# A change to a kernel

A Trainium2 kernel in raw Bass. Each change is traced through the code before it is run; then its result is given, and at the end why.

## The inputs

From the reference program:

~~~python
kernel_name = 'mk_decoder_postln_d2_seqx_r8_77da6e'
~~~

The reference program's inputs, by name, type and shape:

~~~text
x: float32 [32, 64, 512]
ctx_4096: float32 [32, 64, 512]
L0_attn_Wq: float32 [512, 512]
L0_attn_Wk: float32 [512, 128]
L0_attn_Wv: float32 [512, 128]
L0_attn_Wo: float32 [512, 512]
L0_xattn_Wq: float32 [64, 64]
L0_xattn_bq: float32 [64]
L0_xattn_Wk: float32 [64, 64]
L0_xattn_bk: float32 [64]
L0_xattn_Wv: float32 [64, 64]
L0_xattn_bv: float32 [64]
L0_xattn_Wo: float32 [64, 64]
L0_xattn_bo: float32 [64]
L0_ffn_w_gate: float32 [1376, 512]
L0_ffn_w_up: float32 [1376, 512]
L0_ffn_w_down: float32 [512, 1376]
L1_attn_Wq: float32 [4096, 512]
L1_attn_Wk_down: float32 [256, 512]
L1_attn_Wv_down: float32 [256, 512]
L1_attn_Wk_up: float32 [1024, 256]
L1_attn_Wv_up: float32 [1024, 256]
L1_attn_Wo: float32 [512, 4096]
L1_xattn_Wq: float32 [512, 64]
L1_xattn_Wk: float32 [512, 64]
L1_xattn_Wv: float32 [512, 64]
L1_xattn_Wo: float32 [64, 512]
L1_xattn_bo: float32 [64]
L1_xattn_g: float32 [1, 64, 1]
L1_ffn_gate_qweight: int32 [64, 1376]
L1_ffn_gate_scales: float16 [4, 1376]
L1_ffn_gate_zeros: int32 [4, 172]
L1_ffn_up_qweight: int32 [64, 1376]
L1_ffn_up_scales: float16 [4, 1376]
L1_ffn_up_zeros: int32 [4, 172]
L1_ffn_down_qweight: int32 [172, 512]
L1_ffn_down_scales: float16 [11, 512]
L1_ffn_down_zeros: int32 [11, 64]
~~~

## The kernel

This version passes the check below. Parts that the changes do not touch are left out, as marked.

~~~python
from contextlib import ExitStack
import numpy as np
import concourse.bass as bass
from concourse import mybir
ALU = mybir.AluOpType
ACT = mybir.ActivationFunctionType
AX = mybir.AxisListType
F32 = mybir.dt.float32
F16 = mybir.dt.float16
I32 = mybir.dt.int32
RMAX = bass.bass_isa.ReduceOp.max
P = 128
B, S, D = 32, 64, 512
ROWS = B * S
NT = ROWS // P
DC = D // P
# ... lines 17 to 29 left out
    def sb(self, name, shape, dt=F32):
        return self.stack.enter_context(self.nc.sbuf_tensor(f"{self.name}_{name}", shape, dt))
    def ps(self, name, shape):
        return self.stack.enter_context(self.nc.psum_tensor(f"{self.name}_{name}", shape, F32))
    def sem(self, name):
        self.sems.append(self.nc.alloc_semaphore(f"{self.name}_{name}"))
        return self.sems[-1]
    def block(self):
        return self.nc.Block()
def wait_apart(eng, sem, turn, held):
    eng.wait_ge(sem, turn)
    eng.sem_inc(held, 1)
# ... lines 42 to 53 left out
        self.held = s.sem("held")
# ... lines 55 to 86 left out
def attention0(nc, x_in, x_out, wq, wk, wv, wo, k):
    NH, HD, NKV = 32, 16, 8
    NQK = (NH + NKV) * HD
    with Scope(nc, "a0") as s:
# ... lines 91 to 152 left out
        with s.block() as block:
# ... lines 154 to 283 left out
            def _(act):
# ... lines 285 to 296 left out
                def values(turn):
                    act.wait_ge(v_held, turn)
                    for b in range(2):
                        for e in range(2):
                            ins = nc.scalar.copy(vpair[64 * e:64 * e + 64, b, :, e, :], v_hold[64 * b:64 * b + 64, :, :])
# ... lines 302 to 339 left out
            def _(dve):
                def rotate(turn):
# ... lines 342 to 345 left out
                    for e in range(2):
                        ins = nc.vector.tensor_tensor(rot_b[:, :, e::2], src[:, :, 1 - e::2],
# ... lines 348 to 351 left out
                def pairs(turn):
                    dve.wait_ge(k_turned, turn)
                    for a in range(DC):
                        for b in range(2):
                            ins = nc.vector.tensor_tensor(
# ... lines 357 to 360 left out
                def softmax_a(turn):
                    dve.wait_ge(scores_ready, turn)
                    for j in range(4):
                        for a in range(DC):
                            h = 8 * a + 2 * j
                            ins = nc.vector.tensor_tensor(sc[:, h:h + 2, :], ps_s[:, j, a, :, :],
# ... lines 367 to 413 left out
            def _(pool):
                def copies(turn):
                    pool.wait_ge(rot_ready, turn)
                    nc.gpsimd.tensor_tensor(krep[:, :, :, :],
                                            rot_a[:, NH:NH + NKV, :].unsqueeze(2).broadcast_to([P, NKV, 4, HD]),
                                            rot_b[:, NH:NH + NKV, :].unsqueeze(2).broadcast_to([P, NKV, 4, HD]),
                                            ALU.add).then_inc(krep_ready, 1)
                pool.wait_ge(consts, N_CONST)
                for t in range(1, 4):
                    copies(t)
                with pool.Fori(2, NT - 1) as t:
                    norm.root(pool, t - 1, m_half)
                    copies(t + 2)
                norm.root(pool, NT - 2, m_half)
                norm.root(pool, NT - 1, m_half)
                norm.root(pool, NT, m_half)
MAGIC = 12582912.0
QMAX = 65535.0
class Quant:
    SCALE, INV, LO, HI = range(4)
    def __init__(self, s, keep, name, parts):
        self.ends = s.sb(f"{name}_ends", [P, 2, parts])
# ... lines 436 to 439 left out
        self.step = s.sem(f"{name}_step")
    def get(self, n):
        return self.par[:, n:n + 1]
    def vector(self, nc, dve):
        step, t = self.step, self.tmp
# ... lines 445 to 465 left out
def cross0(nc, x_in, ctx, x_out, w, k, xq):
# ... lines 467 to 473 left out
    with Scope(nc, "c0") as s:
# ... lines 475 to 530 left out
        with s.block() as block:
            @block.sync
            def _(sp):
                for dst, src in ((ident[:, :], k["ident"]), (heads[:, :], k["heads"]), (m_half[:, :], k["m_half"]),
                                 (wts[:, :, :], w["wts"]), (bias[:, :], w["bias"])):
                    sp.dma_start(dst, src).then_inc(consts, 16)
# ... lines 537 to 634 left out
            def _(act):
# ... lines 636 to 645 left out
                def exps(turn, n):
                    act.wait_ge(centred, turn + 1)
                    act.wait_ge(wide_ready, turn * 4)
                    nc.scalar.activation(pr[:, :, :, :], dots[:, :, :, :], ACT.Exp, scale=HD ** -0.5).then_inc(exp_ready, 1)
# ... lines 650 to 671 left out
            def _(dve):
                def product(turn, p):
# ... lines 674 to 681 left out
                    nc.vector.tensor_tensor(prod_v[:, m % RV, :], q[:, :], kp[:, p:p + D], ALU.mult).then_inc(prod_v_ready, 1)
# ... lines 683 to 690 left out
                def softmax_b(turn):
                    dve.wait_ge(exp_ready, turn)
                    nc.vector.tensor_reduce(sm[:, :, :], pr[:, :, :, :].rearrange("p t w h -> p t h w"), AX.X,
                                            ALU.add).then_inc(sum_ready, 1)
                    dve.wait_ge(sum_ready, turn)
                    nc.vector.reciprocal(rs[:, :, :], sm[:, :, :]).then_inc(inv_ready, 1)
# ... lines 697 to 700 left out
                def value(turn, n, p):
                    dve.wait_ge(spread, (turn + 1) * W + p + 1)
                    dve.wait_ge(added, ((turn - 1) * SUMS + p // SUM) * ADDS + max(p % SUM, 1))
                    nc.vector.tensor_tensor(pv[:, p % SUM, :], ps_e[:, p % 2, :], vp[:, n, p:p + D], ALU.mult).then_inc(pv_ready, 1)
# ... lines 705 to 709 left out
                def ends(turn):
                    nc.vector.tensor_reduce(xq.ends[:, 0, bass.ds(turn - 1, 1)], norm.xn[:, :], AX.X, ALU.max)
                    nc.vector.tensor_reduce(xq.ends[:, 1, bass.ds(turn - 1, 1)], norm.xn[:, :], AX.X, ALU.min, negate=True
                                            ).then_inc(ends_ready, 1)
                def turn_of(t, n, before=True, soft=True, scored=True):
# ... lines 715 to 720 left out
                    for p in range(W):
# ... lines 722 to 728 left out
                        if p == 5 and before:
                            norm.normed(dve, t - 1)
                            ends(t - 1)
                        if p == 7 and soft:
                            softmax_b(t + 1)
                nc.vector.memset(xq.ends[:, :, :], 0.0)
                nc.vector.memset(kp[:, :], 0.0)
                nc.vector.memset(vp[:, :, :], 0.0).then_inc(padded, 1)
                dve.sem_inc(norm.stored, 16)
                dve.sem_inc(norm.y_ready, 1)
                dve.sem_inc(centred, 1)
                dve.sem_inc(dots_ready, 1)
                dve.sem_inc(v_ready, 1)
                dve.sem_inc(wide_ready, 4)
                dve.sem_inc(spread, 2 * W)
                dve.sem_inc(pv_ready, 2 * W)
                dve.sem_inc(added, ADDS)
                dve.sem_inc(sum_used, SUMS)
# ... lines 747 to 763 left out
                ends(NT)
# ... lines 765 to 767 left out
                dve.wait_ge(xq.step, Quant.DONE)
            @block.gpsimd
            def _(pool):
                def product(turn, m):
# ... lines 772 to 777 left out
                    nc.gpsimd.tensor_tensor(prod_p[:, m % RP, :], q[:, :], kp[:, p:p + D], ALU.mult).then_inc(prod_p_ready, 1)
                def add(turn, p):
# ... lines 780 to 786 left out
                    nc.gpsimd.tensor_tensor(summed[:, m, :], a, pv[:, e, :], ALU.add).then_inc(added, 1)
                def turn_of(t, before=True, scored=True):
                    for p in range(W):
                        if scored and p % 4 == 0:
                            product(t + 2, p // 4)
                        if p % SUM:
                            add(t, p)
# ... lines 794 to 808 left out
INTER = 1376
IT = (INTER + P - 1) // P
LAST = INTER - (IT - 1) * P
NG = ROWS // D
def tile_rows(it):
    return LAST if it == IT - 1 else P
def ffn0(nc, x_in, x_out, w_gate, w_up, w_down, up_scratch, k, xq):
    with Scope(nc, "f0") as s:
# ... lines 817 to 820 left out
        gq, uq, sq, oq = (Quant(s, s, n, NG * IT) for n in ("gate", "up", "silu", "prod"))
        with Scope(nc, "f0w") as sw:
            wgu = sw.sb("wgu", [P, 2, DC, INTER])
            quantise_weights(nc, w_gate, w_up, w_down, k, ident, m_half, inner, wgu, wd, (gq, uq, sq, oq))
            gate_up(nc, x_in, up_scratch, ident, xq, wgu, inner, gq, uq, sq)
        product(nc, up_scratch, inner, uq, sq, oq)
        down0(nc, x_in, x_out, inner, wd, oq, m_half)
def quantise_weights(nc, w_gate, w_up, w_down, k, ident, m_half, inner, wgu, wd, quants):
    BLK = 32
    with Scope(nc, "f0q") as s:
        nat = s.sb("nat", [P, 2, INTER])
# ... lines 832 to 838 stand in the diff
        nat_in = [s.sem(f"nat_loaded{n}") for n in range(2)]
        step = s.sem("step")
        nat_used = s.sem("nat_used")
        rounded = s.sem("rounded")
        turned = s.sem("turned")
        kept = s.sem("kept")
        zeroed = s.sem("zeroed")
        GU, DN = IT, DC
        STEPS = 5
        with s.block() as block:
            @block.sync
            def _(sp):
                sp.dma_start(ident[:, :], k["ident"]).then_inc(consts, 16)
                sp.dma_start(m_half[:, :], k["m_half"]).then_inc(consts, 16)
                def load(n, r0, rows_, turn, down=False):
                    if down:
                        sp.dma_start(nat[0:rows_, n, :], w_down[r0:r0 + rows_, :] if isinstance(r0, int) else
                                     w_down[bass.ds(r0, rows_), :]).then_inc(nat_in[n], 16)
                    else:
                        for m, src in enumerate((w_gate, w_up)):
                            sp.dma_start(nat[0:rows_, n, m * D:m * D + D], src[bass.ds(r0, rows_), :]
                                         ).then_inc(nat_in[n], 16)
                load(0, 0, P, 1)
                load(1, P, P, 2)
                with sp.Fori(0, GU // 2 - 1) as j:
                    for n in range(2):
                        sp.wait_ge(nat_used, 2 * j + n + 1)
                        load(n, (2 * j + n + 2) * P, P, 0)
                sp.wait_ge(nat_used, GU - 2)
                load(0, (IT - 1) * P, LAST, GU)
                for d in range(DN):
                    sp.wait_ge(nat_used, GU - 1 + d)
                    load((GU + d) % 2, d * P, P, 0, down=True)
            def piece_counts(t):
# ... lines 873 to 879 stand in the diff
                    flat = rnd[0:rows_, n, 0:width]
# ... lines 881 to 890 stand in the diff
                    dve.wait_ge(turned, turn)
                    nc.vector.tensor_tensor(dst, src, inv[0:rows_, 0:nbk].unsqueeze(2).broadcast_to([rows_, nbk, BLK]),
                                            ALU.mult).then_inc(nat_used, 1)
                    dve.wait_ge(nat_used, turn)
# ... lines 895 to 903 stand in the diff
                dve.sem_inc(turned, 2)
# ... lines 905 to 928 stand in the diff
                        mm = pe.transpose(ps[0:r, n, it * P:(it + 1) * P], rnd[:, n, it * P:it * P + r], ident[:, :])
                    mm.then_inc(turned, 1)
                pe.wait_ge(consts, 32)
                with pe.Fori(0, GU // 2) as j:
                    for n in range(2):
                        gate_up_piece(n, P, 2 * j + n + 1)
                gate_up_piece(0, LAST, GU)
                for t in range(GU, GU + DN):
                    down_piece(t % 2, t + 1)
            @block.scalar
            def _(act):
                def gate_up_piece(n, r0, rows_, turn):
                    act.wait_ge(turned, turn + 2)
                    nc.scalar.copy(wgu[:, :, :, bass.ds(r0, rows_)].rearrange("p m c r -> p (m c) r"),
                                   ps[:, n, 0:2 * DC * P].rearrange("p (c r) -> p c r", r=P)[:, :, 0:rows_]).then_inc(kept, 1)
                act.sem_inc(kept, 2)
                with act.Fori(0, GU // 2) as j:
                    for n in range(2):
                        gate_up_piece(n, (2 * j + n) * P, P, 2 * j + n + 1)
                gate_up_piece(0, (IT - 1) * P, LAST, GU)
                for d in range(DN):
                    t = GU + d
                    act.wait_ge(turned, t + 3)
                    nc.scalar.copy(wd[:, 0:IT - 1, d * P:(d + 1) * P],
                                   ps[:, t % 2, 0:(IT - 1) * P].rearrange("p (i r) -> p i r", r=P))
                    nc.scalar.copy(wd[0:LAST, IT - 1, d * P:(d + 1) * P],
                                   ps[0:LAST, t % 2, (IT - 1) * P:IT * P]).then_inc(kept, 1)
                act.wait_ge(kept, GU + DN + 2)
def gate_up(nc, x_in, up_scratch, ident, xq, wgu, inner, gq, uq, sq):
# ... lines 958 to 965 stand in the diff
        ps_t = s.ps("ps_t", [P, 2, DC, P])
        ps_w = s.ps("ps_w", [P, 4, D])
        x_loaded = [s.sem(f"x_loaded{n}") for n in range(2)]
        x_step = s.sem("x_step")
        x_read = s.sem("x_read")
        x_rounded = s.sem("x_rounded")
        x_turned = s.sem("x_turned")
        xqT_ready = s.sem("xqT_ready")
        gate_done = s.sem("gate_done")
        gate_kept = s.sem("gate_kept")
        gate_ends = s.sem("gate_ends")
        up_done = s.sem("up_done")
        up_kept = s.sem("up_kept")
        up_ends = s.sem("up_ends")
        up_stored = [s.sem(f"up_stored{n}") for n in range(RU)]
        g_step = s.sem("g_step")
        g_ready = s.sem("g_ready")
# ... lines 983 to 988 stand in the diff
            def _(sp):
                for n in range(2):
                    sp.dma_start(xg[:, n, :], rows(x_in, n)).then_inc(x_loaded[n], 16)
                with sp.Fori(0, NT // 2 - 1) as j:
                    for n in range(2):
                        sp.wait_ge(x_read, 2 * j + n + 1)
                        sp.dma_start(xg[:, n, :], rows(x_in, 2 * j + n + 2)).then_inc(x_loaded[n], 16)
                with sp.Fori(0, NG) as g:
                    for it in range(IT):
                        r = tile_rows(it)
                        sp.wait_ge(up_kept, g * IT + it + 3)
                        sp.dma_start(up_scratch[it, 0:r, bass.ds(g * D, D)], up[0:r, it % RU, :]).then_inc(up_stored[it % RU], 16)
                for n in range(RU):
                    sp.wait_ge(up_stored[n], 16 * (NG * len(range(n, IT, RU)) + 1))
            @block.tensor
            def _(pe):
                with pe.Fori(0, NT // 2) as j:
                    for n in range(2):
# ... lines 1007 to 1009 left out
                        for c in range(DC):
                            mm = pe.transpose(ps_t[:, n, c, :], xr[:, n, c * P:(c + 1) * P], ident[:, :])
                        mm.then_inc(x_turned, 1)
                pe.wait_ge(xqT_ready, NT + 2)
                for m, done, kept in ((0, gate_done, gate_kept), (1, up_done, up_kept)):
                    with pe.Fori(0, NG) as g:
                        for it in range(IT):
                            r = tile_rows(it)
                            bank = 2 * m + it % 2
                            pe.wait_ge(kept, g * IT + it + (2 if it == 0 else 1))
                            for c in range(DC):
                                mm = pe.matmul(ps_w[0:r, bank, :], wgu[:, m, c, it * P:it * P + r],
                                               xqT[:, c, bass.ds(g * D, D)], start=c == 0, stop=c == DC - 1)
                            mm.then_inc(done, 1)
            @block.scalar
            def _(act):
                act.sem_inc(xqT_ready, 2)
                with act.Fori(0, NT // 2) as j:
                    for n in range(2):
                        turn = 2 * j + n + 1
                        act.wait_ge(x_turned, turn + 2)
                        nc.scalar.copy(xqT[:, :, bass.ds((turn - 1) * P, P)], ps_t[:, n, :, :]).then_inc(xqT_ready, 1)
                with act.Fori(0, NG) as g:
                    for it in range(IT):
                        r = tile_rows(it)
                        act.wait_ge(gate_done, g * IT + it + 1)
                        nc.scalar.copy(inner[0:r, it, bass.ds(g * D, D)], ps_w[0:r, it % 2, :]).then_inc(gate_kept, 1)
                with act.Fori(0, NG) as g:
                    for it in range(IT):
                        r = tile_rows(it)
                        u = g * IT + it
                        act.wait_ge(up_done, u + 1)
                        act.wait_ge(up_ends, u + 1 + (it < RU - 1))
                        act.wait_ge(up_stored[it % RU], 16 * (g * len(range(it % RU, IT, RU)) + it // RU + 1))
                        nc.scalar.copy(up[0:r, it % RU, :], ps_w[0:r, 2 + it % 2, :]).then_inc(up_kept, 1)
                        act.wait_ge(g_ready, u + 1)
                        act.wait_ge(silu_ready, u + 1 + (it == 0))
                        nc.scalar.activation(th[0:r, it % 2, :], inner[0:r, it, bass.ds(g * D, D)], ACT.Tanh,
                                             scale=0.5).then_inc(th_ready, 1)
            @block.vector
            def _(dve):
                with dve.Fori(0, NT // 2) as j:
                    for n in range(2):
# ... lines 1053 to 1055 left out
                        nc.vector.tensor_scalar(xr[:, n, :], xg[:, n, :], xq.get(1), MAGIC, ALU.mult, ALU.add).then_inc(x_read, 1)
                        dve.wait_ge(x_read, turn)
                        nc.vector.tensor_scalar(xr[:, n, :], xr[:, n, :], xq.get(2), xq.get(3), ALU.max, ALU.min).then_inc(x_step, 1)
                        dve.wait_ge(x_step, turn)
                        nc.vector.tensor_scalar(xr[:, n, :], xr[:, n, :], MAGIC, xq.get(0), ALU.subtract, ALU.mult
                                                ).then_inc(x_rounded, 1)
                with dve.Fori(0, NG) as g:
                    for it in range(IT):
                        r = tile_rows(it)
                        u = g * IT + it
                        dve.wait_ge(gate_kept, u + 3)
                        part = inner[0:r, it, bass.ds(g * D, D)]
                        nc.vector.tensor_reduce(gq.ends[0:r, 0, bass.ds(u, 1)], part, AX.X, ALU.max)
                        nc.vector.tensor_reduce(gq.ends[0:r, 1, bass.ds(u, 1)], part, AX.X, ALU.min, negate=True).then_inc(gate_ends, 1)
                dve.wait_ge(gate_ends, N)
# ... lines 1071 to 1108 stand in the diff
                dve.wait_ge(sq.step, Quant.DONE)
            @block.gpsimd
            def _(pool):
                pool.sem_inc(x_turned, 2)
                pool.sem_inc(gate_kept, 2)
                pool.sem_inc(up_kept, 2)
                pool.sem_inc(up_ends, RU)
                pool.sem_inc(silu_ready, 2)
# ... lines 1117 to 1122 stand in the diff
    C = 1024
    PER = ROWS // C
    with Scope(nc, "f0p") as s:
        up = s.sb("up", [P, 2, PER, C])
        up_in = [s.sem(f"up_in{n}") for n in range(2)]
        up_read = s.sem("up_read")
        u_step = s.sem("u_step")
        held = s.sem("held")
        u_ready = s.sem("u_ready")
        g_step = s.sem("g_step")
        ends = s.sem("ends")
        done = s.sem("done")
        with s.block() as block:
            @block.sync
            def _(sp):
                def load(n, it, r):
                    sp.dma_start(up[0:r, n, :, :].rearrange("p h c -> p (h c)"),
                                 up_scratch[bass.ds(it, 1), 0:r, :].rearrange("o p c -> (o p) c")).then_inc(up_in[n], 16)
                load(0, 0, P)
                load(1, 1, P)
                with sp.Fori(0, (IT - 1) // 2 - 1) as j:
                    for n in range(2):
                        sp.wait_ge(done, PER * (2 * j + n + 1))
                        load(n, 2 * j + n + 2, P)
                sp.wait_ge(done, PER * (IT - 2))
                load(0, IT - 1, LAST)
            def each(loop_engine, body):
                with loop_engine.Fori(0, (IT - 1) // 2) as j:
                    for n in range(2):
                        for h in range(PER):
                            body(n, 2 * j + n, P, h, (2 * j + n) * PER + h, j + 1)
                for h in range(PER):
                    body(0, IT - 1, LAST, h, (IT - 1) * PER + h, (IT - 1) // 2 + 1)
            @block.gpsimd
            def _(pool):
                def body(n, it, r, h, u, loads):
                    part = up[0:r, n, h, :]
                    wait_apart(pool, up_in[n], loads * 16, held)
                    nc.gpsimd.tensor_scalar(part, part, uq.get(1)[0:r], MAGIC, ALU.mult, ALU.add).then_inc(u_step, 1)
                    wait_apart(pool, u_step, 2 * u + 1, held)
                    nc.gpsimd.tensor_scalar(part, part, uq.get(3)[0:r], uq.get(2)[0:r], ALU.min, ALU.max).then_inc(u_step, 1)
                    wait_apart(pool, u_step, 2 * u + 2, held)
                    nc.gpsimd.tensor_scalar(part, part, -MAGIC, uq.get(0)[0:r], ALU.add, ALU.mult).then_inc(u_ready, 1)
                each(pool, body)
                pool.wait_ge(held, 3 * IT * PER)
                oq.pool(nc, pool)
            @block.vector
            def _(dve):
                def body(n, it, r, h, u, loads):
                    part = inner[0:r, bass.ds(it, 1), h * C:(h + 1) * C].rearrange("p o c -> p (o c)")
                    nc.vector.tensor_scalar(part, part, sq.get(1)[0:r], MAGIC, ALU.mult, ALU.add).then_inc(g_step, 1)
                    dve.wait_ge(g_step, 3 * u + 1)
                    nc.vector.tensor_scalar(part, part, sq.get(2)[0:r], sq.get(3)[0:r], ALU.max, ALU.min).then_inc(g_step, 1)
                    dve.wait_ge(g_step, 3 * u + 2)
                    nc.vector.tensor_scalar(part, part, MAGIC, sq.get(0)[0:r], ALU.subtract, ALU.mult).then_inc(g_step, 1)
                    dve.wait_ge(g_step, 3 * u + 3)
                    dve.wait_ge(u_ready, u + 1)
                    nc.vector.tensor_tensor(part, part, up[0:r, n, h, :], ALU.mult).then_inc(done, 1)
                    dve.wait_ge(done, u + 1)
                    nc.vector.tensor_reduce(oq.ends[0:r, 0, bass.ds(u, 1)], part, AX.X, ALU.max)
                    nc.vector.tensor_reduce(oq.ends[0:r, 1, bass.ds(u, 1)], part, AX.X, ALU.min, negate=True).then_inc(ends, 1)
                each(dve, body)
                dve.wait_ge(ends, IT * PER)
                oq.vector(nc, dve)
                dve.wait_ge(oq.step, Quant.DONE)
def down0(nc, x_in, x_out, inner, wd, oq, m_half):
    with Scope(nc, "f0d") as s:
        xres = s.sb("xres", [P, D])
        o = s.sb("o", [P, 2, IT, P])
        norm = Norm(nc, s, ahead=2)
        ps_y = s.ps("ps_y", [P, 2, D])
        xres_in = s.sem("xres_in")
        o_step = s.sem("o_step")
        o_ready = s.sem("o_ready")
        y_done = s.sem("y_done")
        with s.block() as block:
            @block.sync
            def _(sp):
                sp.dma_start(xres[:, :], rows(x_in, 0)).then_inc(xres_in, 16)
                with sp.Fori(0, NT - 1) as i:
                    sp.wait_ge(norm.y_ready, i + 3)
                    sp.dma_start(xres[:, :], rows(x_in, i + 1)).then_inc(xres_in, 16)
                    norm.store(sp, x_out, i, i + 1)
                norm.store(sp, x_out, NT - 1, NT)
                sp.wait_ge(norm.stored, 16 * (NT + 1))
            @block.tensor
            def _(pe):
                with pe.Fori(0, NT // 2) as j:
                    for n in range(2):
                        turn = 2 * j + n + 1
                        pe.wait_ge(o_ready, turn)
                        pe.wait_ge(norm.y_ready, turn)
                        for it in range(IT):
                            r = tile_rows(it)
                            mm = pe.matmul(ps_y[:, n, :], o[0:r, n, it, :], wd[0:r, it, :], start=it == 0, stop=it == IT - 1)
                        mm.then_inc(y_done, 1)
            @block.vector
            def _(dve):
                def round_(turn, n):
                    part = inner[:, :, bass.ds((turn - 1) * P, P)]
                    dve.wait_ge(y_done, turn)
                    nc.vector.tensor_scalar(o[:, n, :, :], part, oq.get(1), MAGIC, ALU.mult, ALU.add).then_inc(o_step, 1)
                    dve.wait_ge(o_step, 2 * turn - 1)
                    nc.vector.tensor_scalar(o[:, n, :, :], o[:, n, :, :], oq.get(2), oq.get(3), ALU.max, ALU.min).then_inc(o_step, 1)
                    dve.wait_ge(o_step, 2 * turn)
                    nc.vector.tensor_scalar(o[:, n, :, :], o[:, n, :, :], MAGIC, oq.get(0), ALU.subtract, ALU.mult
                                            ).then_inc(o_ready, 1)
                def finish(turn, n):
                    dve.wait_ge(xres_in, turn * 16)
                    dve.wait_ge(y_done, turn + 2)
                    nc.vector.tensor_tensor(norm.y[:, :], ps_y[:, n, :], xres[:, :], ALU.add).then_inc(norm.y_ready, 1)
                    norm.vector(dve, turn)
                dve.sem_inc(norm.stored, 16)
                dve.sem_inc(y_done, 2)
                dve.sem_inc(norm.y_ready, 2)
# ... lines 1238 to 1248 left out
            def _(pool):
                with pool.Fori(0, NT) as i:
                    norm.root(pool, i + 1, m_half)
# ... lines 1252 to 1265 left out
def latents(nc, x_in, w, lat_scratch, k, ident, weights, loaded):
    with Scope(nc, "l1") as s:
# ... lines 1268 to 1282 left out
        def move(copy, t, n):
            kv = t // 2
            for quad in range(4):
                h = 4 * (t % 2) + quad
                for j in range(8):
                    to = 32 * (2 * (j % 2) + kv)
                    ins = copy(
                        lat[to:to + 32, n, j // 2, :].rearrange("p (b h m) -> p b h m", h=8, m=8)[:, :, h, :],
                        ps_c[32 * quad:32 * quad + 32, t, :].rearrange("p (b m j) -> p b m j", m=8, j=8)[:, :, :, j])
            return ins
        with s.block() as block:
            @block.sync
            def _(sp):
                sp.dma_start(ident[:, :], k["ident"]).then_inc(small_in, 16)
                sp.dma_start(wdn[:, :, :], w["down"].rearrange("(c p) n -> p c n", p=P)).then_inc(small_in, 16)
                def load(g):
                    sp.dma_start(xt[:, :, :], x_in[bass.ds(g * D, D), :].rearrange("(t p) n -> p t n", p=P)).then_inc(xt_in, 16)
                load(0)
                sp.dma_start(wku[:, :, :], w["k_up"].rearrange("(c p) n -> p c n", p=P)).then_inc(loaded[0], 16)
                sp.dma_start(wvu[:, :, :], w["v_up"].rearrange("(c p) n -> p c n", p=P)).then_inc(loaded[0], 16)
                for c in range(DC):
                    sp.dma_start(wq[:, c, :], w["q"][c * P:(c + 1) * P, :]).then_inc(loaded[0], 16)
                for c in range(4):
                    sp.dma_start(wo[:, 8 * c:8 * c + 8, :], w["o"].rearrange("(h p) n -> p h n", p=P)[:, 8 * c:8 * c + 8, :]
                                 ).then_inc(loaded[1], 16)
# ... lines 1308 to 1314 left out
                for n in range(2):
                    sp.wait_ge(stored[n], 16 * NG // 2)
            @block.tensor
            def _(pe):
                pe.wait_ge(small_in, 32)
                with pe.Fori(0, NG) as g:
                    pe.wait_ge(xt_in, 16 * g + 16)
                    for t in range(4):
                        pe.wait_ge(xT_ready, 4 * g + t + 1)
                        for c in range(DC):
                            mm = pe.transpose(ps_t[:, t % 2, c, :], xt[:, t, c * P:(c + 1) * P], ident[:, :])
                        mm.then_inc(x_turned, 1)
                    pe.wait_ge(xT_ready, 4 * g + 6)
                    pe.wait_ge(moved_act, g)
                    pe.wait_ge(moved_dve, g)
                    for t in range(4):
                        for c in range(DC):
                            mm = pe.matmul(ps_c[:, t, :], wdn[:, c, t * P:(t + 1) * P], xT[:, c, :],
                                           start=c == 0, stop=c == DC - 1)
                        mm.then_inc(c_done, 1)
            @block.scalar
            def _(act):
                act.sem_inc(xT_ready, 2)
                for g in range(NG):
                    for t in range(4):
                        act.wait_ge(x_turned, 4 * g + t + 1)
                        act.wait_ge(c_done, 4 * g)
                        nc.scalar.copy(xT[:, :, t * P:(t + 1) * P], ps_t[:, t % 2, :, :]).then_inc(xT_ready, 1)
                    if g >= 2:
                        act.wait_ge(stored[g % 2], 16 * (g // 2))
                    for t in (0, 2):
                        act.wait_ge(c_done, 4 * g + t + 1)
                        ins = move(nc.scalar.copy, t, g % 2)
                    ins.then_inc(moved_act, 1)
            @block.vector
            def _(dve):
                for g in range(NG):
                    if g >= 2:
                        dve.wait_ge(stored[g % 2], 16 * (g // 2))
                    for t in (1, 3):
                        dve.wait_ge(c_done, 4 * g + t + 1)
                        ins = move(nc.vector.tensor_copy, t, g % 2)
                    ins.then_inc(moved_dve, 1)
def attend1(nc, x_in, x_out, lat_scratch, k, ident, weights, loaded):
    G, R = NKV1, NH1 // NKV1
    BB = STEP // S
    USES = 2 + 4 + 3 * G
    with Scope(nc, "m1") as s:
# ... lines 1363 to 1404 left out
        with s.block() as block:
            @block.sync
            def _(sp):
# ... lines 1408 to 1417 left out
                with sp.Fori(0, NS - 1) as i:
                    sp.wait_ge(w_done, i * USES + USES)
                    sp.dma_start(xt[:, :, :], pair(x_in, i + 1)).then_inc(xt_in, 16)
                    sp.dma_start(lat[:, :, :], lat_scratch[:, :, bass.ds((i + 1) * STEP, STEP)]).then_inc(lat_in, 16)
# ... lines 1422 to 1497 left out
            def _(act):
                act.sem_inc(w_kept, 2)
                with act.Fori(0, NS) as i:
# ... lines 1501 to 1517 left out
                    for g in range(G):
# ... lines 1519 to 1527 left out
                        for e in range(2):
                            ins = nc.scalar.copy(aT[:, :, e::2, :].rearrange("p r t q -> p t r q"),
# ... lines 1530 to 1563 left out
            def _(pool):
                pool.wait_ge(consts, 32)
                with pool.Fori(0, NT) as i:
                    norm.root(pool, i + 1, m_half)
def cross1(nc, x_in, ctx, x_out, w, k):
    NP2 = 4
    NB = D // P
    with Scope(nc, "c1") as s:
# ... lines 1572 to 1597 left out
        sq = s.sb("sq", [P, D])
# ... lines 1599 to 1642 left out
        scaled = s.sem("scaled")
        CONSTS = (("ident", ident), ("m_half", m_half), ("same_head", same_head), ("seqs", seqs), ("m_half8", m_half8))
        N_CONST = 16 * (len(CONSTS) + 3)
        with s.block() as block:
# ... lines 1647 to 1727 left out
            def _(act):
                act.wait_ge(consts, N_CONST)
                with act.Fori(0, NT) as i:
                    for b in range(2):
# ... lines 1732 to 1735 left out
                        for n in range(NP2):
                            act.wait_ge(kmx_ready, 4 * seq + n + 1)
                            nc.scalar.activation(ek[:, n, :], ps_w[:, n, :], ACT.Exp, bias=kmx[:, n:n + 1],
                                                 accum_out=ksm[:, n:n + 1]).then_inc(ek_ready, 1)
# ... lines 1740 to 1755 left out
            def _(dve):
# ... lines 1757 to 1760 left out
                with dve.Fori(0, NT) as i:
                    for b in range(2):
# ... lines 1763 to 1780 left out
                        for n in range(NB):
                            part = qs[:, n, :].rearrange("p (h d) -> p h d", h=8)
# ... lines 1783 to 1808 left out
            def _(pool):
                pool.wait_ge(consts, N_CONST)
                with pool.Fori(0, NT) as i:
                    pool.wait_ge(nn_ready, i + 1)
                    nc.gpsimd.tensor_tensor(rn[:, :], nn[:, :], m_half8[:, :], ALU.pow).then_inc(rn_ready, 1)
                    norm.root(pool, i + 1, m_half)
# ... lines 1815 to 1823 left out
def unpack(nc, w, k, ident, m_half, weights):
    with Scope(nc, "f1u") as s:
# ... lines 1826 to 1829 left out
        scale = s.sb("scale", [P, 2, IT * D], F16)
# ... lines 1831 to 1835 left out
        done = s.sem("done")
        mats = (("gate", DC, INTER), ("up", DC, INTER), ("down", IT, D))
        LOADS = (4, 4, 6)
        with s.block() as block:
            @block.sync
            def _(sp):
                sp.dma_start(ident[:, :], k["ident"]).then_inc(consts, 16)
                sp.dma_start(m_half[:, :], k["m_half"]).then_inc(consts, 16)
                sp.dma_start(nibble[:, :], k["nibble"]).then_inc(consts, 16)
                for i, (name, kt, n) in enumerate(mats):
                    b = i % 2
                    if i >= 2:
                        sp.wait_ge(done, i - 1)
                    qw = w[f"{name}_q"]
                    for t in range(kt):
                        r = min(P // 8, qw.shape[0] - t * P // 8)
                        src = qw[t * P // 8:t * P // 8 + r, :].unsqueeze(1).broadcast_to([r, 8, n])
                        sp.dma_start(q[0:8 * r, b, t * n:(t + 1) * n], src).then_inc(w_in[b], 16)
                    zs = w[f"{name}_z"].rearrange("g n -> (g n)").unsqueeze(0).broadcast_to([P, kt * n // 8])
                    sp.dma_start(zeros[:, b, 0:kt * n // 8], zs).then_inc(w_in[b], 16)
                    ss = w[f"{name}_s"].rearrange("g n -> (g n)").unsqueeze(0).broadcast_to([P, kt * n])
                    sp.dma_start(scale[:, b, 0:kt * n], ss).then_inc(w_in[b], 16)
            @block.vector
            def _(dve):
                dve.wait_ge(consts, 48)
                count = [0, 0]
                for i, (name, kt, n) in enumerate(mats):
# ... lines 1863 to 1877 left out
                    dst = weights[i]
# ... lines 1879 to 1888 left out
def swiglu(nc, x_in, out, ident, m_half, wg, wu, wd):
    with Scope(nc, "f1m") as s:
# ... lines 1891 to 1893 left out
        th = s.sb("th", [P, 2, D])
# ... lines 1895 to 1908 left out
        th_ready = s.sem("th_ready")
# ... lines 1910 to 1915 left out
            def _(sp):
                def group(g):
                    return x_in[bass.ds(g * D, D), :].rearrange("(t p) n -> p t n", p=P)
                sp.dma_start(xt[:, :, :], group(0)).then_inc(xt_in, 16)
                sp.dma_start(xres[:, :, :], group(0)).then_inc(xres_in, 16)
                with sp.Fori(0, NG - 1) as g:
                    sp.wait_ge(x_turned, 4 * g + 4)
                    sp.dma_start(xt[:, :, :], group(g + 1)).then_inc(xt_in, 16)
                    for t in range(4):
                        norm.store(sp, out, 4 * g + t, 4 * g + t + 1)
                    sp.dma_start(xres[:, :, :], group(g + 1)).then_inc(xres_in, 16)
                for t in range(4):
                    norm.store(sp, out, 4 * (NG - 1) + t, 4 * (NG - 1) + t + 1)
                sp.wait_ge(norm.stored, 16 * (NT + 1))
# ... lines 1930 to 1962 left out
            def _(act):
                act.sem_inc(xT_ready, 2)
                act.sem_inc(y_kept, 2)
                with act.Fori(0, NG) as g:
                    for t in range(4):
                        act.wait_ge(x_turned, 4 * g + t + 1)
                        nc.scalar.copy(xT[:, :, t * P:(t + 1) * P], ps_t[:, t % 2, :, :]).then_inc(xT_ready, 1)
                    for it in range(IT):
                        r = tile_rows(it)
                        act.wait_ge(g_done, g * IT + it + 1)
                        nc.scalar.activation(th[0:r, it % 2, :], ps_g[0:r, it % 2, :], ACT.Tanh, scale=0.5).then_inc(th_ready, 1)
                    for t in range(4):
                        act.wait_ge(y_done, 4 * g + t + 1)
                        act.wait_ge(norm.y_ready, 4 * g + t + 1)
                        nc.scalar.copy(y16[:, t % 2, :], ps_y[:, t % 2, :]).then_inc(y_kept, 1)
# ... lines 1978 to 2003 left out
            def _(pool):
                with pool.Fori(0, NT) as i:
                    norm.root(pool, i + 1, m_half)
# ... lines 2007 to 2051 left out
def kernel(**inputs):
# ... lines 2053 to 2077 left out
    both = lambda a: np.concatenate([a, a], 0)
# ... lines 2079 to 2090 left out
~~~

## The check

Each version is built for the chip and then run in the instruction-level simulator with its race detector on. The run must end, and the outputs must be finite and agree with the reference within bounds. A version can fail by a data race, a semaphore race, a deadlock, NaN or inf, wrong values, a read of memory that it has not written, or a refusal by the build. The simulator fills memory that was never written with NaN and refuses most reads of bytes that still belong to an earlier tile.

## Change 1, to the kernel above

~~~diff
--- before.py
+++ after.py
@@ -832,7 +832,7 @@
         rnd = s.sb("rnd", [P, 2, INTER])
         nb = 2 * DC * P // BLK
         big = s.sb("big", [P, 64])
-        scale = s.sb("scale", [P, 64])
+        scale = s.sb("scale", [P, 2, 64])
         inv = s.sb("inv", [P, 64])
         ps = s.ps("ps", [P, 2, 3 * D])
         consts = s.sem("consts")
@@ -873,7 +873,7 @@
                 return sum(16 * (2 if u < GU else 1) for u in range(t % 2, t + 1, 2))
             @block.vector
             def _(dve):
-                def piece(n, rows_, width, base, loaded):
+                def piece(n, rows_, width, base, loaded, turn):
                     nbk = width // BLK
                     src = nat[0:rows_, n, 0:width].rearrange("p (b e) -> p b e", e=BLK)
                     dst = rnd[0:rows_, n, 0:width].rearrange("p (b e) -> p b e", e=BLK)
@@ -881,10 +881,11 @@
                     dve.wait_ge(nat_in[n], loaded)
                     nc.vector.tensor_reduce(big[0:rows_, 0:nbk], src, AX.X, ALU.max, apply_absolute_value=True).then_inc(step, 1)
                     dve.wait_ge(step, base + 1)
-                    nc.vector.tensor_scalar(scale[0:rows_, 0:nbk], big[0:rows_, 0:nbk], 1.0 / 7.0, 1e-12, ALU.mult,
+                    dve.wait_ge(rounded, turn + 1)
+                    nc.vector.tensor_scalar(scale[0:rows_, n, 0:nbk], big[0:rows_, 0:nbk], 1.0 / 7.0, 1e-12, ALU.mult,
                                             ALU.max).then_inc(step, 1)
                     dve.wait_ge(step, base + 2)
-                    nc.vector.reciprocal(inv[0:rows_, 0:nbk], scale[0:rows_, 0:nbk]).then_inc(step, 1)
+                    nc.vector.reciprocal(inv[0:rows_, 0:nbk], scale[0:rows_, n, 0:nbk]).then_inc(step, 1)
                     dve.wait_ge(step, base + 3)
                     return src, dst, flat, nbk
                 def rest(n, rows_, base, turn, src, dst, flat, nbk):
@@ -895,9 +896,6 @@
                     nc.vector.tensor_scalar(flat, flat, MAGIC, MAGIC + 7.0, ALU.add, ALU.min).then_inc(step, 1)
                     dve.wait_ge(step, base + 4)
                     nc.vector.tensor_scalar(flat, flat, MAGIC - 8.0, MAGIC, ALU.max, ALU.subtract).then_inc(step, 1)
-                    dve.wait_ge(step, base + 5)
-                    nc.vector.tensor_tensor(dst, dst, scale[0:rows_, 0:nbk].unsqueeze(2).broadcast_to([rows_, nbk, BLK]),
-                                            ALU.mult).then_inc(rounded, 1)
                 for q in quants:
                     nc.vector.memset(q.ends[:, :, :], 0.0)
                 nc.vector.memset(inner[96:P, IT - 1, :], 0.0).then_inc(zeroed, 1)
@@ -905,24 +903,38 @@
                 with dve.Fori(0, GU // 2) as j:
                     for n in range(2):
                         base = (2 * j + n) * STEPS
-                        a = piece(n, P, 2 * D, base, 32 * j + 32)
+                        a = piece(n, P, 2 * D, base, 32 * j + 32, 2 * j + n + 1)
                         rest(n, P, base, 2 * j + n + 1, *a)
                 for t in range(GU - 1, GU + DN):
                     r, width = (LAST, 2 * D) if t < GU else (P, INTER)
-                    a = piece(t % 2, r, width, t * STEPS, piece_counts(t))
+                    a = piece(t % 2, r, width, t * STEPS, piece_counts(t), t + 1)
                     rest(t % 2, r, t * STEPS, t + 1, *a)
                 dve.wait_ge(zeroed, 1)
+            @block.gpsimd
+            def _(pool):
+                def scaled(n, rows_, width, turn):
+                    nbk = width // BLK
+                    part = rnd[0:rows_, n, 0:width].rearrange("p (b e) -> p b e", e=BLK)
+                    pool.wait_ge(step, turn * STEPS)
+                    nc.gpsimd.tensor_tensor(part, part, scale[0:rows_, n, 0:nbk].unsqueeze(2).broadcast_to([rows_, nbk, BLK]),
+                                            ALU.mult).then_inc(rounded, 1)
+                pool.sem_inc(rounded, 2)
+                with pool.Fori(0, GU // 2) as j:
+                    for n in range(2):
+                        scaled(n, P, 2 * D, 2 * j + n + 1)
+                for t in range(GU - 1, GU + DN):
+                    scaled(t % 2, *((LAST, 2 * D) if t < GU else (P, INTER)), t + 1)
             @block.tensor
             def _(pe):
                 def gate_up_piece(n, rows_, turn):
-                    pe.wait_ge(rounded, turn)
+                    pe.wait_ge(rounded, turn + 2)
                     pe.wait_ge(kept, turn)
                     for c in range(2 * DC):
                         mm = pe.transpose(ps[:, n, c * P:c * P + rows_], rnd[0:rows_, n, c * P:(c + 1) * P],
                                           ident[0:rows_, 0:rows_])
                     mm.then_inc(turned, 1)
                 def down_piece(n, turn):
-                    pe.wait_ge(rounded, turn)
+                    pe.wait_ge(rounded, turn + 2)
                     pe.wait_ge(kept, turn)
                     for it in range(IT):
                         r = tile_rows(it)
@@ -958,8 +970,9 @@
     SIG = 65536.0
     RU = 4
     with Scope(nc, "f0g") as s:
-        xg = s.sb("xg", [P, 2, D])
-        xr = s.sb("xr", [P, 2, D])
+        work = s.sb("work", [P, 4, D])
+        xg, xr = work[:, 0:2, :], work[:, 2:4, :]
+        junk = work[:, 2:4, :]
         xqT = s.sb("xqT", [P, DC, ROWS])
         up = s.sb("up", [P, RU, D])
         th = s.sb("th", [P, 2, D])
@@ -983,6 +996,9 @@
         th_ready = s.sem("th_ready")
         silu_ready = s.sem("silu_ready")
         silu_ends = s.sem("silu_ends")
+        sig_step = s.sem("sig_step")
+        sig_ready = s.sem("sig_ready")
+        held = s.sem("held")
         N = NG * IT
         with s.block() as block:
             @block.sync
@@ -1071,38 +1087,38 @@
                 gq.vector(nc, dve)
                 dve.wait_ge(gq.step, Quant.DONE)
                 with dve.Fori(0, NG) as g:
+                    def ends(q, part, r, u, after):
+                        for m in range(2):
+                            ins = nc.vector.tensor_scalar(junk[0:r, m, :], part, 1.0 - 2.0 * m, 0.0, ALU.mult, ALU.max,
+                                                          accum_out=q.ends[0:r, m, bass.ds(u, 1)])
+                        ins.then_inc(after, 1)
                     def first(it):
                         r = tile_rows(it)
                         u = g * IT + it
                         part = inner[0:r, it, bass.ds(g * D, D)]
                         nc.vector.tensor_scalar(part, part, gq.get(1)[0:r], MAGIC, ALU.mult, ALU.add).then_inc(g_step, 1)
-                        dve.wait_ge(g_step, 5 * u + 1)
+                        dve.wait_ge(g_step, 2 * u + 1)
                         nc.vector.tensor_scalar(part, part, gq.get(2)[0:r], gq.get(3)[0:r], ALU.max, ALU.min).then_inc(g_step, 1)
-                        dve.wait_ge(g_step, 5 * u + 2)
+                        dve.wait_ge(g_step, 2 * u + 2)
                         nc.vector.tensor_scalar(part, part, MAGIC, gq.get(0)[0:r], ALU.subtract, ALU.mult).then_inc(g_ready, 1)
-                        dve.wait_ge(g_ready, u + 1)
-                        dve.wait_ge(up_kept, u + 3)
-                        nc.vector.tensor_reduce(uq.ends[0:r, 0, bass.ds(u, 1)], up[0:r, it % RU, :], AX.X, ALU.max)
-                        nc.vector.tensor_reduce(uq.ends[0:r, 1, bass.ds(u, 1)], up[0:r, it % RU, :], AX.X, ALU.min,
-                                                negate=True).then_inc(up_ends, 1)
                     def second(it):
                         r = tile_rows(it)
                         u = g * IT + it
                         part = inner[0:r, it, bass.ds(g * D, D)]
-                        t = th[0:r, it % 2, :]
-                        dve.wait_ge(th_ready, u + 1)
-                        nc.vector.tensor_scalar(t, t, SIG / 2, SIG / 2 + MAGIC, ALU.mult, ALU.add).then_inc(g_step, 1)
-                        dve.wait_ge(g_step, 5 * u + 3)
-                        nc.vector.tensor_scalar(t, t, MAGIC + QMAX, MAGIC, ALU.min, ALU.subtract).then_inc(g_step, 1)
-                        dve.wait_ge(g_step, 5 * u + 4)
-                        nc.vector.scalar_tensor_tensor(part, t, 1.0 / SIG, part, ALU.mult, ALU.mult).then_inc(silu_ready, 1)
+                        dve.wait_ge(up_kept, u + 3)
+                        ends(uq, up[0:r, it % RU, :], r, u, up_ends)
+                        dve.wait_ge(sig_ready, u + 1)
+                        nc.vector.scalar_tensor_tensor(part, th[0:r, it % 2, :], 1.0 / SIG, part, ALU.mult, ALU.mult
+                                                       ).then_inc(silu_ready, 1)
                         dve.wait_ge(silu_ready, u + 3)
-                        nc.vector.tensor_reduce(sq.ends[0:r, 0, bass.ds(u, 1)], part, AX.X, ALU.max)
-                        nc.vector.tensor_reduce(sq.ends[0:r, 1, bass.ds(u, 1)], part, AX.X, ALU.min, negate=True).then_inc(g_step, 1)
-                    for it in range(IT):
+                        ends(sq, part, r, u, silu_ends)
+                    first(0)
+                    for it in range(1, IT):
                         first(it)
-                        second(it)
-                dve.wait_ge(g_step, 5 * N)
+                        second(it - 1)
+                    second(IT - 1)
+                dve.wait_ge(up_ends, RU + N)
+                dve.wait_ge(silu_ends, N)
                 uq.vector(nc, dve)
                 sq.vector(nc, dve)
                 dve.wait_ge(uq.step, Quant.DONE)
@@ -1117,6 +1133,16 @@
                 for n in range(RU):
                     pool.sem_inc(up_stored[n], 16)
                 gq.pool(nc, pool)
+                with pool.Fori(0, NG) as g:
+                    for it in range(IT):
+                        r = tile_rows(it)
+                        u = g * IT + it
+                        t = th[0:r, it % 2, :]
+                        wait_apart(pool, th_ready, u + 1, held)
+                        nc.gpsimd.tensor_scalar(t, t, SIG / 2, SIG / 2 + MAGIC, ALU.mult, ALU.add).then_inc(sig_step, 1)
+                        wait_apart(pool, sig_step, u + 1, held)
+                        nc.gpsimd.tensor_scalar(t, t, MAGIC + QMAX, -MAGIC, ALU.min, ALU.add).then_inc(sig_ready, 1)
+                pool.wait_ge(held, 2 * N)
                 uq.pool(nc, pool)
                 sq.pool(nc, pool)
 def product(nc, up_scratch, inner, uq, sq, oq):
~~~

### Trace

1. Hunks in order.
   - `scale` becomes `[P, 2, 64]`, 256 bytes more per partition.
   - `piece` takes `turn` and waits on `rounded`. The final multiply leaves DVE.
   - A Pool stream `scaled` reads `scale[n]`, rewrites `rnd[n]` and increments `rounded`, which it seeds with 2. PE waits become `turn + 2`.
   - `xg`, `xr` and `junk` become views of `work`.
   - `sig_step`, `sig_ready` and `held` are added.
   - DVE runs `first`/`second` with skewed order. `ends` uses `tensor_scalar` with `accum_out`.
   - Pool takes the two sigmoid rounding steps on `th`.

2. Does `step` still count five per piece? The reduce, the scale and the reciprocal give base+1 to base+3, and the two `flat` operations give base+4 and base+5. The `inv` multiply increments `nat_used`. So turn 1 ends at 5, turn 2 at 10 and turn 15 at 75. Pool waits `turn * STEPS`: 5, 10, ..., 75. DVE may already issue the next reduce, whose increment is the sixth. Increments come from one strict-FIFO engine, so the value 5 still means the fifth operation finished.

3. `scale[n]` reuse. Turn t writes it after `dve.wait_ge(rounded, turn + 1)`. With the seed 2, turn 1 needs 2 (the seed) and turn 2 needs 3 (Pool piece 1). Turn 11 needs 12, so ten Pool pieces are done, and turn 15 needs 16. The last reader of slot n was turn t-2, which is covered with one to spare. Could that extra strictness lock? Pool piece t-1 needs `step` at 5(t-1), which DVE reached before turn t and which waits for nothing from turn t. No cycle forms.

4. `rnd[n]`. DVE overwrites at turn t after `turned >= turn`, seeded with 2, so PE has finished t-2. PE waited `rounded >= (t-2)+2`, so Pool had finished t-2 as well. PE turn 1 needs 3, turn 11 needs 13, turn 15 needs 17; the total is 2+15 = 17. The tail matches: `range(GU - 1, GU + DN)` gives t=10 to 14, the first with slot 0, 96 rows and width 1024, the others with 128 rows and width 1376. The 1376 case has nbk=43, inside 64. Each Pool instruction reads the partitions that its own core owns, so the warning about different Q7 cores does not bite.

5. The removed `step, base + 5` wait guarded only the moved multiply. `big` is rewritten by the next reduce after its reader passed base+2, and `inv` after its reader was waited through `nat_used`. At the block's end PE consumes the last `rounded`, and ACT waits `kept` at GU+DN+2, so no Pool access trails behind.

6. The `work` views. The bytes are unchanged: 4*512*4 = 8192 against 2*4096. `junk` shares bytes with `xr`. Can a PE transpose still be reading `xr` when `ends` first writes? DVE passed `gate_kept >= u + 3` earlier. That comes from an ACT copy after `gate_done`, from a matmul which follows all the transposes in PE order, and MATMULs complete in program order. It closes there.

7. `first`: `g_step` goes up by two per u, with waits 2u+1 and 2u+2. At u=0 these are 1 and 2, at u=20 they are 41 and 42, at u=43 they are 87 and 88. The third operation increments `g_ready`. DVE's own wait on `g_ready` is gone; does `second` read `part` unsafely? `second` waits `sig_ready >= u+1`, which Pool gives after `th_ready >= u+1`, which ACT gives after `g_ready >= u+1`. The producer is thus complete, and ACT's read of `inner` is complete before the in-place write.

8. Trips of the skewed order. At g=0 DVE runs first(0), first(1), second(0). ACT copies up 0 with `up_ends` at its seed of 4, and tanh 0 needs `g_ready` 1 and `silu_ready` 2, the seed. tanh 1 needs `silu_ready` 2. tanh 2 needs 3, hence second(0), and first(2) follows second(0). second(0) needs only tanh 0. Middle, u=5: tanh needs `silu_ready` 6, so second(3) is done, and DVE then does first(5), second(4). Boundary, u=11: tanh needs `silu_ready` 13, so second(10) is done, since `th` slot 0 was last used by it=10. DVE runs second(10), then first(0) of g=1. Last, u=43: `silu_ready` 44, second(41). None of these waits for a later DVE operation.

9. `up` slots. For it=0,1,2 of a later group the slot was used three earlier, and the wait is `up_ends >= u+2`, which with seed 4 means ends u-3 are done. DVE reaches that before needing copy u. For it≥4, u+1 covers u-4. At it=3 the previous user is seven earlier. Moving `ends(uq)` into `second` delays the increment but creates no cycle, because second(u-3) depends on copy and tanh u-3 only.

10. Pool on `th`. The first operation waits `th_ready` u+1, the second waits `sig_step` u+1, one increment each. `held` gains 2 per u, 88 in total, equal to `2 * N`. The operands are SBUF fp32, legal on Pool. `MAGIC + QMAX` = 12648447 is below 2^24, and adding `-MAGIC` equals the old subtraction. ACT rewrites the slot only after `silu_ready`, which follows DVE's read.

11. `ends` values. With factors 1 and -1, `ALU.max` against 0 gives max(x,0) and max(-x,0). Does a floor of zero change the parameters? Every `ends` buffer is zeroed, and partitions 96 to 127 of the last tile are never written, so a maximum over the whole buffer already includes 0. This relies on the accumulator folding with `op1`; the Trainium skill does not say which operation it uses. The choice of scalar 0 with max is consistent with that reading, while a sum would give wrong values.

12. `junk` rewrites. second(9) and second(10) are adjacent with no `first` between, so `ends(sq)` of 9 is followed by `ends(uq)` of 10 on the same bytes. Both are DVE writes from one strict-FIFO pipeline, nobody reads `junk`, and the skill's stale case concerns a read after a write. Within one call the two m values use different halves of `junk`, and the two accumulator columns also differ. Final waits: `up_ends` 4+44 = 48 matches `RU + N`, and `silu_ends` has no visible seed and reaches 44. Both precede `uq.vector` and `sq.vector`.

13. Weighing. No count or slot reuse fails. The remaining risk is the `accum_out` fold and its register-held column, then the unread overlapping writes to `junk`. The riskiest new access is Pool's in-place `rnd[n]` and `scale[n]` use, closed by `pool.wait_ge(step, turn * STEPS)` and `dve.wait_ge(rounded, turn + 1)`. The forecast is a pass.

Verdict before the run: it passes the check (chance of passing: 80 in 100).

### Result

The version failed with a data race.

~~~text
RaceCondition: Single-core race (core 0)
WRITE(f0g_work) without proper synchronization with prior op WRITE(f0g_work) which is DVE instruction #1583, but this WRITE is only synchronized with DVE instructions through #1582.
Prior Instruction I-5658 : DVE TensorScalarPtr out=[dt.float32@f0g_work_set+1024:[[2048, 128], [1, 512]], dt.float32@f0_silu_ends_set:R[DVE_tmp_5656][[88, 128], [1, 1]]] in=[dt.float32@f0_inner_set:R[DVE_tmp_5584][[22528, 128], [1, 512]], 1, 0] op0=AluOpType.mult reverse0=False op1=AluOpType.max reverse1=False apply_transpose=False is_tensor_scalar_addr=False is_scalar_tensor_tensor=False is_tensor_tensor_scan=False negate_second_output=False 
Current Instruction I-5669 : DVE TensorScalarPtr out=[dt.float32@f0g_work_set+1024:[[2048, 96], [1, 512]], dt.float32@f0_up_ends_set:R[DVE_tmp_5667][[88, 96], [1, 1]]] in=[dt.float32@f0g_up_set+1024:[[2048, 96], [1, 512]], 1, 0] op0=AluOpType.mult reverse0=False op1=AluOpType.max reverse1=False apply_transpose=False is_tensor_scalar_addr=False is_scalar_tensor_tensor=False is_tensor_tensor_scan=False negate_second_output=False 
~~~

## Why change 1 failed

Another version passed the same check. Against the failing version (the hunks that bear on the fault; 3 others are left out):

~~~diff
--- before.py
+++ after.py
@@ -970,9 +970,8 @@
     SIG = 65536.0
     RU = 4
     with Scope(nc, "f0g") as s:
-        work = s.sb("work", [P, 4, D])
-        xg, xr = work[:, 0:2, :], work[:, 2:4, :]
-        junk = work[:, 2:4, :]
+        xg = s.sb("xg", [P, 2, D])
+        xr = s.sb("xr", [P, 2, D])
         xqT = s.sb("xqT", [P, DC, ROWS])
         up = s.sb("up", [P, RU, D])
         th = s.sb("th", [P, 2, D])
@@ -1088,10 +1087,8 @@
                 dve.wait_ge(gq.step, Quant.DONE)
                 with dve.Fori(0, NG) as g:
                     def ends(q, part, r, u, after):
-                        for m in range(2):
-                            ins = nc.vector.tensor_scalar(junk[0:r, m, :], part, 1.0 - 2.0 * m, 0.0, ALU.mult, ALU.max,
-                                                          accum_out=q.ends[0:r, m, bass.ds(u, 1)])
-                        ins.then_inc(after, 1)
+                        nc.vector.tensor_reduce(q.ends[0:r, 0, bass.ds(u, 1)], part, AX.X, ALU.max)
+                        nc.vector.tensor_reduce(q.ends[0:r, 1, bass.ds(u, 1)], part, AX.X, ALU.min, negate=True).then_inc(after, 1)
                     def first(it):
                         r = tile_rows(it)
                         u = g * IT + it
~~~

The message names both instructions. I-5658 is the `m = 0` pass of `ends(sq, part, r, u, silu_ends)`: 128 rows, input `inner`, output `f0g_work` at +1024, which is `junk[:, 0, :]`. I-5669 is the `m = 0` pass of `ends(uq, ...)`: 96 rows and `up` at +1024, slot 2, so `it` = 10. The prior write is thus in `second(9)`.

Elsewhere `first` lies between two `second` calls, and its `g_step` waits cover the earlier DVE writes. After the loop's `second(9)` comes `second(IT - 1)` directly. Its only wait before writing `junk` is `dve.wait_ge(up_kept, u + 3)`, ACT's copy, which does not imply that `ends(sq)` of tile 9 finished. The last DVE self-wait, `silu_ready` at u + 3, reaches the `scalar_tensor_tensor` in front of it, likely #1582; the write is #1583.

The deciding rule is the message's: two DVE writes to the same bytes need a wait or an explicit drain, even in queue order.

The repair drops `junk` and uses `tensor_reduce` into separate `ends` columns. The shared write is gone, so this is a cure.

Only the checker objects. `junk` is never read, `xr` is dead by then, and the accumulator outputs go to different tensors, so either write order leaves the same results. The skill's measured stale case is a read after a write.

The trace in hindsight. Step 12 found the exact pair, `second(9)` and `second(10)` with no `first` between, then closed it with "Both are DVE writes from one strict-FIFO pipeline, nobody reads `junk`". That argues the values are harmless; it does not show an ordering that the race detector accepts. The check counts a data race as a failure whatever the bytes are used for. The printed code takes a self-wait before the second and the third DVE rewrite of `part` in `first`, and the VectorE page says the DRAIN after each operation is not a data-visibility fence. Listing the waits between the two `ends` calls would have left only `up_kept`, an ACT count.

Step 13 ranked this place below the `accum_out` fold and chose Pool's use of `rnd` as the riskiest access. The fold in step 11 stays unsettled; the passing version avoids it by using `tensor_reduce`. The recounted numbers of steps 2 to 4 and 7 to 10 hold.

To carry over. When a change gives several same-engine instructions one throwaway output, list for every adjacent pair, including the peeled call after a skewed loop, the wait that covers the earlier write. That nobody reads the bytes does not satisfy the race detector.
